# A change to a kernel

A Trainium2 kernel in raw Bass. Each change is traced through the code before it is run; then its result is given, and at the end why.

## The inputs

From the reference program:

~~~python
kernel_name = 'mk_adaln_attn_ffn_d1_seqx_r8_b8c92d'
~~~

The reference program's inputs, by name, type and shape:

~~~text
x: float32 [128, 32, 512]
cond_128: float32 [128, 128]
fside_S_0: float32 [32]
L0_cond_W0: float32 [128, 128]
L0_cond_b0: float32 [128]
L0_cond_W1: float32 [128, 128]
L0_cond_b1: float32 [128]
L0_cond_W2: float32 [128, 8]
L0_cond_b2: float32 [8]
L0_cond_weight: float32 [8, 32, 32, 1]
L0_cond_bias_k: float32 [8, 32]
L0_attn_in_proj_w: float32 [10304, 512]
L0_attn_conv_weight: float32 [6144, 4]
L0_attn_conv_bias: float32 [6144]
L0_attn_dt_bias: float32 [64]
L0_attn_A_log: float32 [64]
L0_attn_D: float32 [64]
L0_attn_norm_weight: float32 [4096]
L0_attn_out_proj_w: float32 [512, 4096]
L0_cond2_weight: float32 [32, 8, 9]
L0_cond2_c_weight: float32 [32, 128]
L0_ffn_qweight: int32 [8, 512, 16]
L0_ffn_lut4: float32 [512, 16]
L0_ffn_lut8: float32 [512, 256]
L0_ffn_bias: float32 [512]
~~~

## The kernel

This version passes the check below. Parts that the changes do not touch are left out, as marked.

~~~python
from contextlib import ExitStack
import concourse.bass as bass
from concourse import mybir
F32 = mybir.dt.float32
F32R = mybir.dt.float32r
I32 = mybir.dt.int32
U8 = mybir.dt.uint8
ALU = mybir.AluOpType
ACT = mybir.ActivationFunctionType
AX = mybir.AxisListType
ds = bass.ds
P = 128
NB, L, DM = 128, 32, 512
TOK = NB * L
BLK = 512
NBLK = TOK // BLK
TT = BLK // P
BT = P // L
KC = DM // P
H, HP, NS, G = 64, 64, 128, 8
INNER = H * HP
GN = G * NS
CONV = INNER + 2 * GN
HG = H // G
GI = INNER // G
CT = GI // P
TAPS = 4
EPS = 1e-5
NEXP = 8
NCODE = 256
OT = DM // P
NIT = G * NBLK
NW4, NW8 = 15, 17
NLOW = 16
KW = 9
R = 4
NQ = (KW - 1 + R - 1) // R + 1
XW = DM + R * (NQ - 1)
CG = 8
NSQ = P
NCBQ = KW * R
MASK_T2 = 64.0 * 64.0 * (1.0 + 2.0 ** -23)
DECAY_FLOOR = -200.0
LOGA_CAP = 85.0
PASSES = ((0, 0), (0, 1), (1, 0))
NCV = 2 + CT
NWC = NCV + CT + KC
SEGB = TT * HG * L // 512
NSTAGE = 4
PREP = 8
PROJ_BANK = (0, 1, 2, 0, 1, 2, 0, 1, 2, 0)
class Shared:
    pass
def stage1(nc, a, sh):
    with ExitStack() as ctx:
        def sb(name, shape, dt=F32):
            return ctx.enter_context(nc.sbuf_tensor(name, shape, dt))
        def sem(name):
            return ctx.enter_context(nc.semaphore(name))
        cond = sb("cond", [NB, 128])
        cond_t = sb("cond_t", [128, NB])
        cw = sb("cw", [L, 128])
        cw_t = sb("cw_t", [128, L])
        w0 = sb("w0", [128, 128])
        w1 = sb("w1", [128, 128])
        b0 = sb("b0", [128, 1])
        b1 = sb("b1", [128, 1])
        w2 = sb("w2", [128, NEXP])
        b2 = sb("b2", [NB, NEXP])
        experts = sb("experts", [NEXP, L * L])
        bias_k = sb("bias_k", [NEXP, L])
        side = sb("side", [NB, L])
        h1 = sb("h1", [128, NB])
        h2 = sb("h2", [128, NB])
        logit = sb("logit", [NB, NEXP])
        nmax = sb("nmax", [NB, 1])
        esum = sb("esum", [NB, 1])
        erec = sb("erec", [NB, 1])
        att = sb("att", [NB, NEXP])
        att_t = sb("att_t", [NEXP, NB])
        agg = sb("agg", [NB, L, L])
        aggb = sb("aggb", [NB, 2, L], F32R)
        ctxb = sb("ctxb", [NB, L])
        mix = sb("mix", [P, NBLK * TT, P])
        aggb_row = sb("aggb_row", [2, TOK], F32R)
        ones_row = sb("ones_row", [2, P], F32R)
        wdt = sb("wdt", [H, DM])
        wdt_t = sb("wdt_t", [P, 2, KC, H], F32R)
        dtb = sb("dtb", [H, 1])
        dt_t = sb("dt_t", [H, TOK])
        sp_e = sb("sp_e", [H, BLK])
        alog = sb("alog", [P, H])
        xb = [sb(f"xb{u}", [P, TT, DM]) for u in range(2)]
        ht = [sb(f"ht_out{u}", [P, 2, KC, BLK], F32R) for u in range(2)]
        qw = sb("qw", [P, OT, 8, 16], I32)
        high_bits = sb("high_bits", [P, 4, OT, DM], U8)
        hi_sum = sb("hi_sum", [P, OT, DM])
        lut4 = sb("lut4", [P, OT, NLOW])
        leaf = [sb(f"leaf4_{n}", [P, DM]) for n in range(3)]
        w4 = sb("w4", [P, OT, DM])
        p_mlp = ctx.enter_context(nc.psum_tensor("p_mlp", [P, 512], F32))
        p_agg = [ctx.enter_context(nc.psum_tensor(f"p_agg{u}", [P, 512], F32)) for u in range(2)]
        p_wdt = ctx.enter_context(nc.psum_tensor("p_wdt", [P, 512], F32))
        p_h = [ctx.enter_context(nc.psum_tensor(f"p_h{u}", [P, 512], F32)) for u in range(2)] + p_agg
        p_dt = [ctx.enter_context(nc.psum_tensor(f"p_dt{u}", [P, 512], F32)) for u in range(2)]
        s_ld = sem("s1_loaded")
        s_q = sem("s1_q_loaded")
        s_const = sem("s1_const")
        s_pe = sem("s1_pe")
        s_act = sem("s1_act")
        s_dve = sem("s1_dve")
# ... lines 112 to 120 left out
        s_dtpos = sem("s1_dtpos")
        s_dtexp = sem("s1_dtexp")
        s_dtsp = sem("s1_dtsp")
        s_dtT = sem("s1_dtT")
        s_dt = sem("s1_dt")
        s_neg = sem("s1_neg")
        s_bits = sem("s1_bits")
        s_lutx = sem("s1_lutx")
        s_w4 = sem("s1_w4")
        with nc.Block() as block:
            @block.sync
            def _(sp):
                small = [(cond[:, :], a["cond_128"]), (cw[:, :], a["L0_cond2_c_weight"]),
                         (w0[:, :], a["L0_cond_W0"]), (w1[:, :], a["L0_cond_W1"]),
                         (b0[:, :], a["L0_cond_b0"].rearrange("(p o) -> p o", o=1)),
                         (b1[:, :], a["L0_cond_b1"].rearrange("(p o) -> p o", o=1)),
                         (w2[:, :], a["L0_cond_W2"]),
                         (b2[:, :], a["L0_cond_b2"].partition_broadcast(NB)),
                         (experts[:, :], a["L0_cond_weight"].rearrange("k o i u -> k (o i u)")),
                         (bias_k[:, :], a["L0_cond_bias_k"]),
                         (side[:, :], a["fside_S_0"].partition_broadcast(NB)),
                         (wdt[:, :], a["L0_attn_in_proj_w"][INNER + CONV:INNER + CONV + H, :]),
                         (dtb[:, :], a["L0_attn_dt_bias"].rearrange("(p o) -> p o", o=1)),
                         (alog[:, :], a["L0_attn_A_log"].partition_broadcast(P))]
                for dst, src in small:
                    sp.dma_start(dst, src).then_inc(s_ld, 16)
                sh.n_small = 16 * len(small)
                x_blk = a["x"].rearrange("b i d -> (b i) d").rearrange("(j t p) d -> j p t d", t=TT, p=P)
                def load_x(j, u):
                    sp.dma_start(xb[u][:, :, :], x_blk[ds(j, 1)].rearrange("o p t d -> p (o t) d")).then_inc(s_x[u], 16)
                for u in range(2):
                    sp.sem_inc(s_hst[u], 16)
                    load_x(u, u)
                sp.wait_ge(s_dve, 11)
                sp.dma_start(sh.agg_d.rearrange("b i o -> b (i o)"), agg[:, :, :].rearrange("b i o -> b (i o)")).then_inc(s_rt, 16)
                sp.dma_start(sh.aggb_d.rearrange("h b o -> b h o"), aggb[:, :, :].bitcast(F32)).then_inc(s_rt, 16)
                sp.dma_start(sh.ctxb_d, ctxb[:, :]).then_inc(s_rt, 16)
                sp.wait_ge(s_rt, 48)
                sp.wait_ge(s_const, 4)
                agg_v = sh.agg_d.rearrange("(t c) i o -> c i t o", c=BT)
                for c in range(BT):
                    sp.dma_start(mix[c * L:(c + 1) * L, :, c * L:(c + 1) * L], agg_v[c]).then_inc(s_mix, 16)
                sp.dma_start(aggb_row[:, :].bitcast(F32), sh.aggb_d.rearrange("h b o -> h (b o)")).then_inc(s_mix, 16)
                with sp.Fori(0, NBLK // 2 - 1) as jj:
                    for u in range(2):
                        sp.wait_ge(s_hp, KC * (2 * jj + u + 1))
                        load_x(2 * jj + u + 2, u)
                        sp.wait_ge(s_lo, KC * (2 * jj + u + 1) + KC)
                        sp.dma_start(sh.h_d[ds(2 * jj + u, 1)].rearrange("o p n -> p (o n)"),
                                     ht[u][:, :, :, :].rearrange("p a k n -> p (a k n)").bitcast(F32)).then_inc(s_hst[u], 16)
                for u in range(2):
                    sp.wait_ge(s_lo, KC * (NBLK - 2 + u + 1) + KC)
                    sp.dma_start(sh.h_d[NBLK - 2 + u], ht[u][:, :, :, :].rearrange("p a k n -> p (a k n)").bitcast(F32)).then_inc(s_hst[u], 16)
                for u in range(2):
                    sp.wait_ge(s_hst[u], 16 * (NBLK // 2) + 16)
                sp.wait_ge(s_w4, NW4 * OT)
                sp.dma_start(sh.w4_d, w4[:, :, :].rearrange("p t i -> p (t i)")).then_inc(s_rt, 16)
                sp.wait_ge(s_rt, 64)
            @block.gpsimd
            def _(pool):
                q_v = a["L0_ffn_qweight"].rearrange("n (t p) w -> t p n w", p=P)
                for t in range(OT):
                    pool.dma_start(qw[:, t, :, :], q_v[t]).then_inc(s_q, 16)
                pool.dma_start(lut4[:, :, :], a["L0_ffn_lut4"].rearrange("(t p) c -> p t c", p=P)).then_inc(s_q, 16)
                pool.dma_start(sh.lut8[:, :, :], a["L0_ffn_lut8"].rearrange("(t p) c -> p t c", p=P)).then_inc(s_q, 16)
                pool.memset(sh.ident[:, :], 0.0).then_inc(s_const, 1)
                pool.memset(ones_row[:, :].bitcast(F32), 1.0).then_inc(s_const, 1)
                pool.wait_ge(s_const, 2)
                pool.affine_select(out=sh.ident[:, :], in_=sh.ident[:, :], compare_op=ALU.not_equal, fill=1.0,
                                   base=0, pattern=[[-1, P]], channel_multiplier=1).then_inc(s_const, 1)
                pool.memset(mix[:, :, :], 0.0).then_inc(s_const, 1)
                pool.iota(sh.code_no[:, :], pattern=[[1, NLOW]], base=0, channel_multiplier=0,
                          allow_small_or_imprecise_dtypes=True).then_inc(s_const, 1)
                pool.memset(sh.mask_cb[:, :], 1.0).then_inc(s_const, 1)
                pool.memset(sh.mask_gt[:, :], 1.0).then_inc(s_const, 1)
                pool.wait_ge(s_const, 7)
                n = 7
                for m, tri in ((sh.mask_cb, "le"), (sh.mask_gt, "gt")):
                    v = m[:, :].rearrange("p (c l) -> p c l", l=L)
                    sel = [(0, [[-L, BT], [0, L]], 1), (L - 1, [[L, BT], [0, L]], -1)]
                    sel.append((0, [[L, BT], [1, L]], -1) if tri == "le" else (-1, [[-L, BT], [-1, L]], 1))
                    for base, pat, cm in sel:
                        pool.affine_select(out=v, in_=v, compare_op=ALU.is_ge, fill=0.0, base=base, pattern=pat,
                                           channel_multiplier=cm).then_inc(s_const, 1)
                        n += 1
                        pool.wait_ge(s_const, n)
                pool.memset(sh.neg_half[:, :], -0.5).then_inc(s_const, 1)
                pool.memset(sh.ones[:, :], 1.0).then_inc(s_const, 1)
            @block.tensor
            def _(pe):
                pe.wait_ge(s_ld, sh.n_small)
                pe.wait_ge(s_const, 4)
                pe.transpose(p_mlp[:, 0:NB], cond[:, :], sh.ident[:, :])
                pe.transpose(p_mlp[:, NB:NB + L], cw[:, :], sh.ident[0:L, 0:L]).then_inc(s_pe, 1)
                for k in range(KC):
                    ins = pe.transpose(p_wdt[:, k * H:(k + 1) * H], wdt[:, k * P:(k + 1) * P], sh.ident[0:H, 0:H])
                ins.then_inc(s_pe, 1)
                pe.wait_ge(s_dve, 2)
                pe.matmul(p_mlp[:, 160:160 + L], cond_t[:, :], cw_t[:, :], start=True, stop=True).then_inc(s_pe, 1)
                pe.matmul(p_mlp[:, 256:256 + NB], w0[:, :], cond_t[:, :], start=True, stop=True).then_inc(s_pe, 1)
                pe.wait_ge(s_act, 2)
                pe.matmul(p_mlp[:, 384:384 + NB], w1[:, :], h1[:, :], start=True, stop=True).then_inc(s_pe, 1)
                pe.wait_ge(s_act, 3)
                pe.matmul(p_mlp[:, 192:192 + NEXP], h2[:, :], w2[:, :], start=True, stop=True).then_inc(s_pe, 1)
                pe.wait_ge(s_dve, 7)
                pe.transpose(p_agg[0][0:NEXP, 0:NB], att[:, :], sh.ident[:, :]).then_inc(s_pe, 1)
                pe.wait_ge(s_dve, 8)
                for u in range(2):
                    pe.matmul(p_agg[u][:, :], att_t[:, :], experts[:, u * 512:(u + 1) * 512], start=True, stop=True)
                pe.matmul(p_mlp[:, 208:208 + L], att_t[:, :], bias_k[:, :], start=True, stop=True).then_inc(s_pe, 1)
                pe.wait_ge(s_mix, 16 * (BT + 1))
                with pe.Fori(0, NBLK // 2) as jj:
                    def mix_chunk(u, k):
                        j = 2 * jj + u
                        pe.wait_ge(s_lo, KC * j + k + 1)
                        for t in range(TT):
                            pe.matmul(p_h[k][:, t * P:(t + 1) * P], xb[u][:, t, k * P:(k + 1) * P],
                                      mix[:, ds(TT * j + t, 1), :].rearrange("p o n -> p (o n)"),
                                      start=(t == 0), stop=False, skip_group_check=True)
                        pe.matmul(p_h[k][:, :], ones_row[:, :], aggb_row[:, ds(BLK * j, BLK)],
                                  start=False, stop=True, skip_group_check=True).then_inc(s_hp, 1)
                    def dt_block(u):
                        j = 2 * jj + u
                        pe.wait_ge(s_lo, KC * (j + 1) + KC)
                        pe.wait_ge(s_dtpos, j + 1)
                        for n, (l, r) in enumerate(PASSES):
                            for k in range(KC):
                                ins = pe.matmul(p_dt[u][0:H, :], wdt_t[:, l, k, :], ht[u][:, r, k, :],
                                                start=(n == 0 and k == 0), stop=(n == 2 and k == KC - 1))
                        ins.then_inc(s_dtp, 1)
                    pe.wait_ge(s_x[0], 16 * jj + 16)
                    for k in range(KC):
                        mix_chunk(0, k)
                    pe.wait_ge(s_x[1], 16 * jj + 16)
                    mix_chunk(1, 0)
                    mix_chunk(1, 1)
                    dt_block(0)
                    mix_chunk(1, 2)
                    mix_chunk(1, 3)
                    dt_block(1)
                pe.wait_ge(s_dtpos, NBLK + 2)
                for j in range(NBLK):
                    pe.wait_ge(s_dtsp, j + 2)
                    pe.wait_ge(s_dt, j + 1)
                    for t in range(TT):
                        ins = pe.transpose(p_dt[j % 2][:, t * H:(t + 1) * H], dt_t[:, j * BLK + t * P:j * BLK + (t + 1) * P], sh.ident[0:H, 0:H])
                    ins.then_inc(s_dtT, 1)
            @block.scalar
            def _(act):
                act.wait_ge(s_pe, 2)
                act.activation(wdt_t[:, 0, :, :].rearrange("p k h -> p (k h)"), p_wdt[:, 0:KC * H], ACT.Copy).then_inc(s_act, 1)
                act.wait_ge(s_pe, 4)
                act.activation(h1[:, :], p_mlp[:, 256:256 + NB], ACT.Gelu, bias=b0[:, :]).then_inc(s_act, 1)
                act.wait_ge(s_pe, 5)
                act.activation(h2[:, :], p_mlp[:, 384:384 + NB], ACT.Gelu, bias=b1[:, :]).then_inc(s_act, 1)
                act.wait_ge(s_dve, 5)
                act.activation(att[:, :], logit[:, :], ACT.Exp, bias=nmax[:, :], accum_out=esum[:, :]).then_inc(s_act, 1)
                act.wait_ge(s_const, 15)
                act.activation(sh.mask_gtr[:, :], sh.mask_gt[:, :], ACT.Copy).then_inc(s_neg, 1)
                act.wait_ge(s_neg, 2)
                act.activation(sh.neg_a[:, :], alog[:, :], ACT.Exp).then_inc(s_neg, 1)
                def softplus_log(j, u):
                    act.wait_ge(s_dtp, j + 1)
                    act.wait_ge(s_dtsp, j + 1)
                    act.activation(sp_e[:, :], p_dt[u][0:H, :], ACT.Abs, bias=dtb[:, :]).then_inc(s_dtabs, 1)
                    act.wait_ge(s_dtabs, j + 1)
                    act.activation(sp_e[:, :], sp_e[:, :], ACT.Exp, scale=-1.0).then_inc(s_dtexp, 1)
                    act.wait_ge(s_dtexp, 2 * j + 1)
                    act.activation(sp_e[:, :], sp_e[:, :], ACT.Ln, bias=1.0).then_inc(s_dtexp, 1)
                def high_pair(jj, first):
                    for u in range(2):
                        act.wait_ge(s_hst[u], 16 * jj + 16)
                        act.wait_ge(s_dtpos, 2 * jj + u + 1)
                        for k in range(KC):
                            act.wait_ge(s_hp, KC * (2 * jj + u) + k + 1)
                            act.activation(ht[u][:, 0, k, :], p_h[k][:, :], ACT.Copy).then_inc(s_hi, 1)
                        if not (first and u == 0):
                            softplus_log(2 * jj + u - 1, 1 - u)
                high_pair(0, True)
                with act.Fori(1, NBLK // 2) as jj:
                    high_pair(jj, False)
                softplus_log(NBLK - 1, 1)
            @block.vector
            def _(dve):
                qbyte = qw[:, :, :, :].rearrange("p t n w -> p (t n w)").bitcast(U8).rearrange(
                    "p (t n w k) -> p n t w k", t=OT, n=8, k=4)
                def take_bits(first, last):
                    for half, planes in enumerate((sh.low_bits, high_bits)):
                        for s in range(first, last):
                            ins = dve.tensor_scalar(planes[:, :, :, :].rearrange("p n t (w s) -> p n t w s", s=32)[:, :, :, :, s],
                                                    qbyte[:, 4 * half:4 * half + 4, :, :, s // 8], s % 8, 1,
                                                    ALU.logical_shift_right, ALU.bitwise_and)
                    ins.then_inc(s_bits, 1)
                dve.sem_inc(s_lo, KC)
                dve.sem_inc(s_dtpos, 2)
                dve.sem_inc(s_dtsp, 1)
                dve.sem_inc(s_dt, 2)
                dve.wait_ge(s_pe, 1)
                dve.tensor_copy(cond_t[:, :], p_mlp[:, 0:NB]).then_inc(s_dve, 1)
                dve.tensor_copy(cw_t[:, :], p_mlp[:, NB:NB + L]).then_inc(s_dve, 1)
                dve.wait_ge(s_act, 1)
                dve.tensor_tensor(wdt_t[:, 1, :, :].rearrange("p k h -> p (k h)"), p_wdt[:, 0:KC * H],
                                  wdt_t[:, 0, :, :].rearrange("p k h -> p (k h)").bitcast(F32), ALU.subtract).then_inc(s_dve, 1)
                dve.wait_ge(s_q, 16 * (OT + 2))
                take_bits(0, 14)
                dve.wait_ge(s_pe, 6)
                dve.tensor_tensor(logit[:, :], p_mlp[:, 192:192 + NEXP], b2[:, :], ALU.add).then_inc(s_dve, 1)
                dve.wait_ge(s_dve, 4)
                dve.tensor_reduce(nmax[:, :], logit[:, :], axis=AX.X, op=ALU.max, negate=True).then_inc(s_dve, 1)
                dve.wait_ge(s_act, 4)
                dve.reciprocal(erec[:, :], esum[:, :]).then_inc(s_dve, 1)
                dve.wait_ge(s_dve, 6)
                dve.tensor_scalar(att[:, :], att[:, :], erec[:, :], None, ALU.mult).then_inc(s_dve, 1)
                dve.wait_ge(s_pe, 7)
                dve.tensor_copy(att_t[:, :], p_agg[0][0:NEXP, 0:NB]).then_inc(s_dve, 1)
                take_bits(14, 32)
                dve.wait_ge(s_pe, 8)
                for u in range(2):
                    half = L // 2
                    dve.tensor_copy(agg[:, :, u * half:(u + 1) * half].rearrange("b i o -> b o i"),
                                    p_agg[u][:, :].rearrange("b (o i) -> b o i", i=L))
                dve.tensor_copy(aggb[:, 0, :], p_mlp[:, 208:208 + L]).then_inc(s_dve, 1)
                dve.tensor_tensor(ctxb[:, :], p_mlp[:, 160:160 + L], side[:, :], ALU.add).then_inc(s_dve, 1)
                dve.wait_ge(s_dve, 9)
                dve.tensor_tensor(aggb[:, 1, :], p_mlp[:, 208:208 + L], aggb[:, 0, :].bitcast(F32), ALU.subtract).then_inc(s_dve, 1)
                dve.wait_ge(s_ld, sh.n_small)
                dve.wait_ge(s_neg, 1)
                dve.tensor_scalar(alog[:, :], alog[:, :], LOGA_CAP, None, ALU.min).then_inc(s_neg, 1)
                for lut in (lut4, sh.lut8):
                    pair = lut[:, :, :].rearrange("p t (c u) -> p t c u", u=2).bitcast(I32)
                    dve.tensor_tensor(pair[:, :, :, 1], pair[:, :, :, 1], pair[:, :, :, 0], ALU.bitwise_xor).then_inc(s_lutx, 1)
                dve.wait_ge(s_bits, 2)
                dve.tensor_scalar(sh.mask0[:, :, :], sh.low_bits[:, 0, :, :], -1.0, None, ALU.mult).then_inc(s_bits, 1)
                dve.scalar_tensor_tensor(hi_sum[:, :, :], high_bits[:, 1, :, :], 2.0, high_bits[:, 0, :, :],
                                         ALU.mult, ALU.add).then_inc(s_bits, 1)
                for b in (2, 3):
                    dve.wait_ge(s_bits, 2 + b)
                    dve.scalar_tensor_tensor((hi_sum if b == 2 else sh.hi)[:, :, :], high_bits[:, b, :, :], float(1 << b), hi_sum[:, :, :],
                                             ALU.mult, ALU.add).then_inc(s_bits, 1)
                dve.wait_ge(s_const, 15)
                dve.tensor_reduce(sh.mask_le[:, :], sh.mask_cb[:, :].rearrange("p (c l) -> p l c", l=L), axis=AX.X,
                                  op=ALU.add).then_inc(s_bits, 1)
                dve.wait_ge(s_neg, 3)
                dve.tensor_scalar(sh.neg_a[:, :], sh.neg_a[:, :], -1.0, None, ALU.mult).then_inc(s_neg, 1)
                dve.wait_ge(s_bits, 7)
                dve.wait_ge(s_lutx, 2)
                def softplus(j, u):
                    blk = dt_t[:, ds(BLK * j, BLK)]
                    dve.wait_ge(s_dtabs, j + 1)
                    dve.tensor_scalar(blk, p_dt[u][0:H, :], dtb[:, :], 0.0, ALU.add, ALU.max).then_inc(s_dtpos, 1)
                    dve.wait_ge(s_dtexp, 2 * j + 2)
                    dve.wait_ge(s_dtpos, j + 3)
                    dve.tensor_tensor(blk, blk, sp_e[:, :], ALU.add).then_inc(s_dtsp, 1)
                def low_pair(jj):
                    def pair(n, dst, done=0):
                        if NW4 * jj + done:
                            dve.wait_ge(s_w4, NW4 * jj + done)
                        dve.tensor_scalar(dst.bitcast(I32), sh.mask0[:, jj, :], lut4[:, jj, 2 * n + 1:2 * n + 2].bitcast(I32),
                                          lut4[:, jj, 2 * n:2 * n + 1].bitcast(I32), ALU.bitwise_and, ALU.bitwise_xor).then_inc(s_w4, 1)
                    def join(b, dst, src, done):
                        dve.wait_ge(s_w4, NW4 * jj + done)
                        dve.copy_predicated(dst, sh.low_bits[:, b, jj, :], src).then_inc(s_w4, 1)
                    def low_part(u, k):
                        dve.wait_ge(s_hi, KC * (2 * jj + u) + k + 1)
                        dve.tensor_tensor(ht[u][:, 1, k, :], p_h[k][:, :], ht[u][:, 0, k, :].bitcast(F32), ALU.subtract).then_inc(s_lo, 1)
                    la, (lb, lc, ld) = w4[:, jj, :], [x[:, :] for x in leaf]
                    low_part(0, 0)
                    pair(0, la)
                    pair(1, lb)
                    low_part(0, 1)
                    pair(2, lc)
# ... lines 392 to 404 left out
                    low_part(1, 1)
                    pair(7, ld, 11)
                    low_part(1, 2)
                    join(1, lc, ld, 12)
                    low_part(1, 3)
                    join(2, lb, lc, 13)
                    softplus(2 * jj, 0)
                    join(3, la, lb, 14)
                for jj in range(NBLK // 2):
                    low_pair(jj)
                softplus(NBLK - 1, 1)
                for j in range(NBLK):
                    dve.wait_ge(s_dtT, j + 1)
                    dve.tensor_copy(sh.dt[:, TT * j:TT * (j + 1), :].rearrange("p t h -> p (t h)"), p_dt[j % 2][:, 0:TT * H]).then_inc(s_dt, 1)
                dve.wait_ge(s_neg, 4)
                dve.wait_ge(s_dt, NBLK + 2)
def stage2(nc, a, sh):
    with ExitStack() as ctx:
        def sb(name, shape, dt=F32):
            return ctx.enter_context(nc.sbuf_tensor(name, shape, dt))
        def sem(name):
            return ctx.enter_context(nc.semaphore(name))
# ... lines 427 to 453 left out
        bank = [ctx.enter_context(nc.psum_tensor(f"bank{n}", [P, 512], F32)) for n in range(8)]
        XT, SEG, CB, YB, OUT, SSQ, NEXT = (3, 4), (5, 7), 6, (6, 7), (2, 3, 4, 5), 6, (5, 1)
# ... lines 456 to 499 left out
        NCP, NDP = 6, 3
        NPJ = NCV + CT
        with nc.Block() as block:
# ... lines 503 to 506 left out
            def load_conv_params(g, queue):
                for lo, n, c0 in ((0, 1, INNER + g * NS), (1, 1, INNER + GN + g * NS), (2, CT, g * GI)):
                    queue.dma_start(cvw[:, lo:lo + n, :], cw[ds(c0, n * P), :].rearrange("(c p) k -> p c k", p=P)).then_inc(s_cvp, 16)
                    queue.dma_start(cvb[:, lo:lo + n], cb[ds(c0, n * P), :].rearrange("(c p) o -> p (c o)", p=P)).then_inc(s_cvp, 16)
            def load_d_norm(g, queue):
# ... lines 512 to 592 left out
            def _(pool):
                pool.sem_inc(s_segr, 2)
                with pool.Fori(0, NIT) as it:
                    for half in range(2):
                        pool.wait_ge(s_adt, 4 * it + 3 + half)
                        pool.wait_ge(s_seg, SEGB * it + SEGB)
                        pool.tensor_tensor(segr[:, half, :, :], adts[:, half, :].bitcast(F32).unsqueeze(2).to_broadcast([P, TT * HG, L]),
                                           sh.mask_le[:, :].unsqueeze(1).to_broadcast([P, TT * HG, L]), ALU.mult).then_inc(s_segr, 1)
                    pool.wait_ge(s_rv, it + 2)
                    pool.tensor_tensor(r[:, :], rv[:, :], sh.neg_half[:, 0:TT], ALU.pow).then_inc(s_r, 1)
# ... lines 603 to 787 left out
                            def pair(n, dst, done):
                                w8_step(done)
                                dve.tensor_scalar(dst.bitcast(I32), sh.mask0[:, wt_tile, :], lut8[:, ds(NLOW * it + 2 * n + 1, 1)],
                                                  lut8[:, ds(NLOW * it + 2 * n, 1)], ALU.bitwise_and, ALU.bitwise_xor).then_inc(s_w8, 1)
                            def join(b, dst, src, done=None):
                                if done is not None:
                                    w8_step(done)
                                    dve.sem_inc(s_w8go, 1)
                                dve.copy_predicated(dst, sh.low_bits[:, b, wt_tile, :], src).then_inc(s_w8, 1)
# ... lines 797 to 903 left out
def stage3(nc, a, sh, out):
    with ExitStack() as ctx:
        def sb(name, shape, dt=F32):
            return ctx.enter_context(nc.sbuf_tensor(name, shape, dt))
        def sem(name):
            return ctx.enter_context(nc.semaphore(name))
# ... lines 910 to 914 left out
        ctxb = sb("ctx_all", [P, TOK])
        bias = sb("bias", [P, DM])
# ... lines 917 to 926 left out
        p_cv = [ctx.enter_context(nc.psum_tensor(f"p_cv{u}", [P, 512], F32)) for u in range(2)]
        p_ss = [ctx.enter_context(nc.psum_tensor(f"p_ss{u}", [P, 512], F32)) for u in range(2)]
        p_y = [[ctx.enter_context(nc.psum_tensor(f"p_y{u}{q}", [P, 512], F32)) for q in range(2)] for u in range(2)]
# ... lines 930 to 1084 left out
            def _(act):
                w_v = a["L0_cond2_weight"].rearrange("(q o) i k -> q i o k", o=CG)
                for s in range(R // 2, R):
                    for q in range(L // CG):
                        lo = s * L + q * CG
                        act.dma_start(cbn[lo:lo + CG, :, :], w_v[q]).then_inc(s_cbn, 16)
                n = 0
                for q in (1, 0):
                    for r in range(R):
                        act.wait_ge(s_wps, n + 1)
                        act.activation(wq[:, q, 0, r, :], p_tr[n % 4][:, :], ACT.Copy).then_inc(s_whi, 1)
                        n += 1
                with act.Fori(0, NBLK) as j:
                    for t in range(TT):
                        act.wait_ge(s_x3, TT * j + t + 3)
                        act.wait_ge(s_y, TT * j + t + 1)
                        act.activation(x3t[:, 0, t, :, :], x3[t % 2][:, :, :], ACT.Copy).then_inc(s_x3hi, 1)
                        act.wait_ge(s_sqs, TT * j + t + 1)
                        act.activation(sq[t % 2][:, :, :], x3[t % 2][:, :, :], ACT.Square).then_inc(s_sq, 1)
# ... lines 1104 to 1175 left out
def build(nc, a, out):
    sh = Shared()
    with ExitStack() as ctx:
        def sb(name, shape, dt=F32):
            return ctx.enter_context(nc.sbuf_tensor(name, shape, dt))
        ctx.enter_context(nc.allow_non_contiguous_dma(reason="parameters laid out by channel, a few KB"))
        sh.ident = sb("ident", [P, P])
        sh.ones = sb("ones", [P, P])
        sh.w8 = sb("w8", [P, OT, DM])
        attn = ctx.enter_context(ExitStack())
        def sb2(name, shape, dt=F32):
            return attn.enter_context(nc.sbuf_tensor(name, shape, dt))
        sh.mask_cb = sb2("mask_cb", [P, P])
        sh.mask_gt = sb2("mask_gt", [P, P])
        sh.mask_gtr = sb2("mask_gtr", [P, P], F32R)
        sh.mask_le = sb2("mask_le", [P, L])
        sh.neg_half = sb2("neg_half", [P, TT])
        sh.code_no = sb2("code_no", [P, NLOW])
        sh.dt = sb2("dt_all", [P, TOK // P, H])
        sh.neg_a = sb2("neg_a", [P, H])
        sh.mask0 = sb2("mask0", [P, OT, DM], I32)
        sh.low_bits = sb2("low_bits", [P, 4, OT, DM], U8)
        sh.hi = sb2("hi_code", [P, OT, DM], U8)
        sh.lut8 = sb2("lut8", [P, OT, NCODE])
        sh.h_d = nc.dram_tensor("h_d", (NBLK, P, 2 * KC * BLK), F32).ap()
        sh.acc_d = nc.dram_tensor("acc_d", (TOK, DM), F32).ap()
        sh.agg_d = nc.dram_tensor("agg_d", (NB, L, L), F32).ap()
        sh.aggb_d = nc.dram_tensor("aggb_d", (2, NB, L), F32).ap()
        sh.ctxb_d = nc.dram_tensor("ctxb_d", (NB, L), F32).ap()
        sh.wt_d = nc.dram_tensor("wt_d", (G, NWC, P, 2 * KC * P), F32).ap()
        sh.w4_d = nc.dram_tensor("w4_d", (P, OT * DM), F32).ap()
# ... lines 1207 to 1210 left out
_INS = ["x", "cond_128", "fside_S_0", "L0_cond_W0", "L0_cond_b0", "L0_cond_W1", "L0_cond_b1", "L0_cond_W2", "L0_cond_b2",
# ... lines 1212 to 1214 left out
def kernel(**inputs):
# ... lines 1216 to 1220 left out
    for name in _INS:
        v = np.ascontiguousarray(inputs[name])
        arrays[f"in_{name}"] = v
        aps[name] = nc.dram_tensor(f"in_{name}", v.shape, mybir.dt.from_np(v.dtype), kind="ExternalInput").ap()
    out = nc.dram_tensor("out_0", (NB, L, DM), F32, kind="ExternalOutput").ap()
# ... lines 1226 to 1229 left out
~~~

## The check

Each version is built for the chip and then run in the instruction-level simulator with its race detector on. The run must end, and the outputs must be finite and agree with the reference within bounds. A version can fail by a data race, a semaphore race, a deadlock, NaN or inf, wrong values, a read of memory that it has not written, or a refusal by the build. The simulator fills memory that was never written with NaN and refuses most reads of bytes that still belong to an earlier tile.

## Change 1, to the kernel above

~~~diff
--- before.py
+++ after.py
@@ -48,6 +48,7 @@
 SEGB = TT * HG * L // 512
 NSTAGE = 4
 PREP = 8
+NLD, NLD2 = 10, 4
 PROJ_BANK = (0, 1, 2, 0, 1, 2, 0, 1, 2, 0)
 class Shared:
     pass
@@ -93,8 +94,8 @@
         xb = [sb(f"xb{u}", [P, TT, DM]) for u in range(2)]
         ht = [sb(f"ht_out{u}", [P, 2, KC, BLK], F32R) for u in range(2)]
         qw = sb("qw", [P, OT, 8, 16], I32)
-        high_bits = sb("high_bits", [P, 4, OT, DM], U8)
-        hi_sum = sb("hi_sum", [P, OT, DM])
+        bits = sb("bits", [P, 8, OT, DM], U8)
+        byte_ones = sb("byte_ones", [P, 4], U8)
         lut4 = sb("lut4", [P, OT, NLOW])
         leaf = [sb(f"leaf4_{n}", [P, DM]) for n in range(3)]
         w4 = sb("w4", [P, OT, DM])
@@ -103,7 +104,9 @@
         p_wdt = ctx.enter_context(nc.psum_tensor("p_wdt", [P, 512], F32))
         p_h = [ctx.enter_context(nc.psum_tensor(f"p_h{u}", [P, 512], F32)) for u in range(2)] + p_agg
         p_dt = [ctx.enter_context(nc.psum_tensor(f"p_dt{u}", [P, 512], F32)) for u in range(2)]
+        p_dtT = [p_mlp, p_wdt]
         s_ld = sem("s1_loaded")
+        s_ld2 = sem("s1_loaded_later")
         s_q = sem("s1_q_loaded")
         s_const = sem("s1_const")
         s_pe = sem("s1_pe")
@@ -127,31 +130,25 @@
         s_bits = sem("s1_bits")
         s_lutx = sem("s1_lutx")
         s_w4 = sem("s1_w4")
+        s_plane = sem("s1_plane")
+        def by_position(plane):
+            return plane.rearrange("p t (w s k) -> p t w k s", s=8, k=4)
         with nc.Block() as block:
             @block.sync
             def _(sp):
-                small = [(cond[:, :], a["cond_128"]), (cw[:, :], a["L0_cond2_c_weight"]),
-                         (w0[:, :], a["L0_cond_W0"]), (w1[:, :], a["L0_cond_W1"]),
-                         (b0[:, :], a["L0_cond_b0"].rearrange("(p o) -> p o", o=1)),
-                         (b1[:, :], a["L0_cond_b1"].rearrange("(p o) -> p o", o=1)),
-                         (w2[:, :], a["L0_cond_W2"]),
-                         (b2[:, :], a["L0_cond_b2"].partition_broadcast(NB)),
-                         (experts[:, :], a["L0_cond_weight"].rearrange("k o i u -> k (o i u)")),
-                         (bias_k[:, :], a["L0_cond_bias_k"]),
-                         (side[:, :], a["fside_S_0"].partition_broadcast(NB)),
-                         (wdt[:, :], a["L0_attn_in_proj_w"][INNER + CONV:INNER + CONV + H, :]),
-                         (dtb[:, :], a["L0_attn_dt_bias"].rearrange("(p o) -> p o", o=1)),
-                         (alog[:, :], a["L0_attn_A_log"].partition_broadcast(P))]
-                for dst, src in small:
+                for dst, src in ((cond[:, :], a["cond_128"]), (w0[:, :], a["L0_cond_W0"]),
+                                 (b0[:, :], a["L0_cond_b0"].rearrange("(p o) -> p o", o=1)),
+                                 (w1[:, :], a["L0_cond_W1"]),
+                                 (b1[:, :], a["L0_cond_b1"].rearrange("(p o) -> p o", o=1)),
+                                 (w2[:, :], a["L0_cond_W2"])):
                     sp.dma_start(dst, src).then_inc(s_ld, 16)
-                sh.n_small = 16 * len(small)
                 x_blk = a["x"].rearrange("b i d -> (b i) d").rearrange("(j t p) d -> j p t d", t=TT, p=P)
                 def load_x(j, u):
                     sp.dma_start(xb[u][:, :, :], x_blk[ds(j, 1)].rearrange("o p t d -> p (o t) d")).then_inc(s_x[u], 16)
                 for u in range(2):
                     sp.sem_inc(s_hst[u], 16)
                     load_x(u, u)
-                sp.wait_ge(s_dve, 11)
+                sp.wait_ge(s_dve, 10)
                 sp.dma_start(sh.agg_d.rearrange("b i o -> b (i o)"), agg[:, :, :].rearrange("b i o -> b (i o)")).then_inc(s_rt, 16)
                 sp.dma_start(sh.aggb_d.rearrange("h b o -> b h o"), aggb[:, :, :].bitcast(F32)).then_inc(s_rt, 16)
                 sp.dma_start(sh.ctxb_d, ctxb[:, :]).then_inc(s_rt, 16)
@@ -178,17 +175,17 @@
                 sp.wait_ge(s_rt, 64)
             @block.gpsimd
             def _(pool):
+                pool.memset(sh.ident[:, :], 0.0).then_inc(s_const, 1)
+                pool.wait_ge(s_const, 1)
+                pool.affine_select(out=sh.ident[:, :], in_=sh.ident[:, :], compare_op=ALU.not_equal, fill=1.0,
+                                   base=0, pattern=[[-1, P]], channel_multiplier=1).then_inc(s_const, 1)
+                pool.memset(ones_row[:, :].bitcast(F32), 1.0).then_inc(s_const, 1)
+                pool.memset(mix[:, :, :], 0.0).then_inc(s_const, 1)
                 q_v = a["L0_ffn_qweight"].rearrange("n (t p) w -> t p n w", p=P)
                 for t in range(OT):
                     pool.dma_start(qw[:, t, :, :], q_v[t]).then_inc(s_q, 16)
                 pool.dma_start(lut4[:, :, :], a["L0_ffn_lut4"].rearrange("(t p) c -> p t c", p=P)).then_inc(s_q, 16)
                 pool.dma_start(sh.lut8[:, :, :], a["L0_ffn_lut8"].rearrange("(t p) c -> p t c", p=P)).then_inc(s_q, 16)
-                pool.memset(sh.ident[:, :], 0.0).then_inc(s_const, 1)
-                pool.memset(ones_row[:, :].bitcast(F32), 1.0).then_inc(s_const, 1)
-                pool.wait_ge(s_const, 2)
-                pool.affine_select(out=sh.ident[:, :], in_=sh.ident[:, :], compare_op=ALU.not_equal, fill=1.0,
-                                   base=0, pattern=[[-1, P]], channel_multiplier=1).then_inc(s_const, 1)
-                pool.memset(mix[:, :, :], 0.0).then_inc(s_const, 1)
                 pool.iota(sh.code_no[:, :], pattern=[[1, NLOW]], base=0, channel_multiplier=0,
                           allow_small_or_imprecise_dtypes=True).then_inc(s_const, 1)
                 pool.memset(sh.mask_cb[:, :], 1.0).then_inc(s_const, 1)
@@ -206,30 +203,39 @@
                         pool.wait_ge(s_const, n)
                 pool.memset(sh.neg_half[:, :], -0.5).then_inc(s_const, 1)
                 pool.memset(sh.ones[:, :], 1.0).then_inc(s_const, 1)
+                pool.memset(byte_ones[:, :], 1).then_inc(s_const, 1)
             @block.tensor
             def _(pe):
-                pe.wait_ge(s_ld, sh.n_small)
-                pe.wait_ge(s_const, 4)
+                pe.wait_ge(s_ld, 16 * NLD)
+                pe.wait_ge(s_const, 2)
                 pe.transpose(p_mlp[:, 0:NB], cond[:, :], sh.ident[:, :])
                 pe.transpose(p_mlp[:, NB:NB + L], cw[:, :], sh.ident[0:L, 0:L]).then_inc(s_pe, 1)
+                pe.wait_ge(s_dve, 2)
+                pe.matmul(p_mlp[:, 256:256 + NB], w0[:, :], cond_t[:, :], start=True, stop=True).then_inc(s_pe, 1)
+                pe.matmul(p_h[0][:, 0:L], cond_t[:, :], cw_t[:, :], start=True, stop=True).then_inc(s_pe, 1)
+                pe.wait_ge(s_act, 1)
+                pe.matmul(p_mlp[:, 384:384 + NB], w1[:, :], h1[:, :], start=True, stop=True).then_inc(s_pe, 1)
+                pe.wait_ge(s_act, 2)
+                pe.matmul(p_mlp[:, 192:192 + NEXP], h2[:, :], w2[:, :], start=True, stop=True).then_inc(s_pe, 1)
+                pe.wait_ge(s_dve, 6)
+                pe.transpose(p_agg[0][0:NEXP, 0:NB], att[:, :], sh.ident[:, :]).then_inc(s_pe, 1)
+                pe.wait_ge(s_dve, 7)
+                for u in range(2):
+                    pe.matmul(p_agg[u][:, :], att_t[:, :], experts[:, u * 512:(u + 1) * 512], start=True, stop=True)
+                pe.matmul(p_mlp[:, 208:208 + L], att_t[:, :], bias_k[:, :], start=True, stop=True).then_inc(s_pe, 1)
+                pe.wait_ge(s_ld2, 16 * NLD2)
                 for k in range(KC):
                     ins = pe.transpose(p_wdt[:, k * H:(k + 1) * H], wdt[:, k * P:(k + 1) * P], sh.ident[0:H, 0:H])
                 ins.then_inc(s_pe, 1)
-                pe.wait_ge(s_dve, 2)
-                pe.matmul(p_mlp[:, 160:160 + L], cond_t[:, :], cw_t[:, :], start=True, stop=True).then_inc(s_pe, 1)
-                pe.matmul(p_mlp[:, 256:256 + NB], w0[:, :], cond_t[:, :], start=True, stop=True).then_inc(s_pe, 1)
-                pe.wait_ge(s_act, 2)
-                pe.matmul(p_mlp[:, 384:384 + NB], w1[:, :], h1[:, :], start=True, stop=True).then_inc(s_pe, 1)
-                pe.wait_ge(s_act, 3)
-                pe.matmul(p_mlp[:, 192:192 + NEXP], h2[:, :], w2[:, :], start=True, stop=True).then_inc(s_pe, 1)
-                pe.wait_ge(s_dve, 7)
-                pe.transpose(p_agg[0][0:NEXP, 0:NB], att[:, :], sh.ident[:, :]).then_inc(s_pe, 1)
-                pe.wait_ge(s_dve, 8)
-                for u in range(2):
-                    pe.matmul(p_agg[u][:, :], att_t[:, :], experts[:, u * 512:(u + 1) * 512], start=True, stop=True)
-                pe.matmul(p_mlp[:, 208:208 + L], att_t[:, :], bias_k[:, :], start=True, stop=True).then_inc(s_pe, 1)
                 pe.wait_ge(s_mix, 16 * (BT + 1))
-                with pe.Fori(0, NBLK // 2) as jj:
+                pe.wait_ge(s_dve, 11)
+                def turn_dt(j, u):
+                    pe.wait_ge(s_dtsp, j + 2)
+                    pe.wait_ge(s_dt, j + 1)
+                    for t in range(TT):
+                        ins = pe.transpose(p_dtT[u][:, t * H:(t + 1) * H], dt_t[:, ds(j * BLK + t * P, P)], sh.ident[0:H, 0:H])
+                    ins.then_inc(s_dtT, 1)
+                def pair_of_blocks(jj, first):
                     def mix_chunk(u, k):
                         j = 2 * jj + u
                         pe.wait_ge(s_lo, KC * j + k + 1)
@@ -255,26 +261,37 @@
                     mix_chunk(1, 0)
                     mix_chunk(1, 1)
                     dt_block(0)
+                    if not first:
+                        turn_dt(2 * jj - 2, 0)
                     mix_chunk(1, 2)
                     mix_chunk(1, 3)
                     dt_block(1)
-                pe.wait_ge(s_dtpos, NBLK + 2)
-                for j in range(NBLK):
-                    pe.wait_ge(s_dtsp, j + 2)
-                    pe.wait_ge(s_dt, j + 1)
-                    for t in range(TT):
-                        ins = pe.transpose(p_dt[j % 2][:, t * H:(t + 1) * H], dt_t[:, j * BLK + t * P:j * BLK + (t + 1) * P], sh.ident[0:H, 0:H])
-                    ins.then_inc(s_dtT, 1)
+                    if not first:
+                        turn_dt(2 * jj - 1, 1)
+                pair_of_blocks(0, True)
+                for jj in range(1, NBLK // 2):
+                    pair_of_blocks(jj, False)
+                turn_dt(NBLK - 2, 0)
+                turn_dt(NBLK - 1, 1)
             @block.scalar
             def _(act):
+                for dst, src in ((cw[:, :], a["L0_cond2_c_weight"]), (b2[:, :], a["L0_cond_b2"].partition_broadcast(NB)),
+                                 (experts[:, :], a["L0_cond_weight"].rearrange("k o i u -> k (o i u)")),
+                                 (bias_k[:, :], a["L0_cond_bias_k"])):
+                    act.dma_start(dst, src).then_inc(s_ld, 16)
+                for dst, src in ((side[:, :], a["fside_S_0"].partition_broadcast(NB)),
+                                 (wdt[:, :], a["L0_attn_in_proj_w"][INNER + CONV:INNER + CONV + H, :]),
+                                 (dtb[:, :], a["L0_attn_dt_bias"].rearrange("(p o) -> p o", o=1)),
+                                 (alog[:, :], a["L0_attn_A_log"].partition_broadcast(P))):
+                    act.dma_start(dst, src).then_inc(s_ld2, 16)
                 act.wait_ge(s_pe, 2)
+                act.activation(h1[:, :], p_mlp[:, 256:256 + NB], ACT.Gelu, bias=b0[:, :]).then_inc(s_act, 1)
+                act.wait_ge(s_pe, 4)
+                act.activation(h2[:, :], p_mlp[:, 384:384 + NB], ACT.Gelu, bias=b1[:, :]).then_inc(s_act, 1)
+                act.wait_ge(s_dve, 4)
+                act.activation(att[:, :], logit[:, :], ACT.Exp, bias=nmax[:, :], accum_out=esum[:, :]).then_inc(s_act, 1)
+                act.wait_ge(s_pe, 8)
                 act.activation(wdt_t[:, 0, :, :].rearrange("p k h -> p (k h)"), p_wdt[:, 0:KC * H], ACT.Copy).then_inc(s_act, 1)
-                act.wait_ge(s_pe, 4)
-                act.activation(h1[:, :], p_mlp[:, 256:256 + NB], ACT.Gelu, bias=b0[:, :]).then_inc(s_act, 1)
-                act.wait_ge(s_pe, 5)
-                act.activation(h2[:, :], p_mlp[:, 384:384 + NB], ACT.Gelu, bias=b1[:, :]).then_inc(s_act, 1)
-                act.wait_ge(s_dve, 5)
-                act.activation(att[:, :], logit[:, :], ACT.Exp, bias=nmax[:, :], accum_out=esum[:, :]).then_inc(s_act, 1)
                 act.wait_ge(s_const, 15)
                 act.activation(sh.mask_gtr[:, :], sh.mask_gt[:, :], ACT.Copy).then_inc(s_neg, 1)
                 act.wait_ge(s_neg, 2)
@@ -296,20 +313,26 @@
                             act.activation(ht[u][:, 0, k, :], p_h[k][:, :], ACT.Copy).then_inc(s_hi, 1)
                         if not (first and u == 0):
                             softplus_log(2 * jj + u - 1, 1 - u)
+                act.wait_ge(s_bits, 1)
+                for b in (1, 2, 3):
+                    act.activation(sh.low_bits[:, b, :, :].rearrange("p t (w k s) -> p t w k s", s=8, k=4), by_position(bits[:, b, :, :]),
+                                   ACT.Copy).then_inc(s_plane, 1)
                 high_pair(0, True)
                 with act.Fori(1, NBLK // 2) as jj:
                     high_pair(jj, False)
                 softplus_log(NBLK - 1, 1)
+                act.wait_ge(s_bits, 6)
+                act.activation(sh.hi[:, :, :].rearrange("p t (w k s) -> p t w k s", s=8, k=4), by_position(bits[:, 4, :, :]),
+                               ACT.Copy).then_inc(s_plane, 1)
             @block.vector
             def _(dve):
-                qbyte = qw[:, :, :, :].rearrange("p t n w -> p (t n w)").bitcast(U8).rearrange(
-                    "p (t n w k) -> p n t w k", t=OT, n=8, k=4)
-                def take_bits(first, last):
-                    for half, planes in enumerate((sh.low_bits, high_bits)):
-                        for s in range(first, last):
-                            ins = dve.tensor_scalar(planes[:, :, :, :].rearrange("p n t (w s) -> p n t w s", s=32)[:, :, :, :, s],
-                                                    qbyte[:, 4 * half:4 * half + 4, :, :, s // 8], s % 8, 1,
-                                                    ALU.logical_shift_right, ALU.bitwise_and)
+                bit_words = bits[:, :, :, :].rearrange("p n t i -> p (n t i)").bitcast(I32)
+                WORDS = OT * DM // 4
+                def take_bits():
+                    v = bit_words.rearrange("p (n t w s) -> p n t w s", n=8, t=OT, s=8)
+                    for s in range(8):
+                        ins = dve.tensor_scalar(v[:, :, :, :, s], qw[:, :, :, :].rearrange("p t n w -> p n t w"), s,
+                                                byte_ones[:, :].bitcast(I32), ALU.logical_shift_right, ALU.bitwise_and)
                     ins.then_inc(s_bits, 1)
                 dve.sem_inc(s_lo, KC)
                 dve.sem_inc(s_dtpos, 2)
@@ -318,52 +341,63 @@
                 dve.wait_ge(s_pe, 1)
                 dve.tensor_copy(cond_t[:, :], p_mlp[:, 0:NB]).then_inc(s_dve, 1)
                 dve.tensor_copy(cw_t[:, :], p_mlp[:, NB:NB + L]).then_inc(s_dve, 1)
-                dve.wait_ge(s_act, 1)
-                dve.tensor_tensor(wdt_t[:, 1, :, :].rearrange("p k h -> p (k h)"), p_wdt[:, 0:KC * H],
-                                  wdt_t[:, 0, :, :].rearrange("p k h -> p (k h)").bitcast(F32), ALU.subtract).then_inc(s_dve, 1)
-                dve.wait_ge(s_q, 16 * (OT + 2))
-                take_bits(0, 14)
+                dve.wait_ge(s_pe, 5)
+                dve.tensor_tensor(logit[:, :], p_mlp[:, 192:192 + NEXP], b2[:, :], ALU.add).then_inc(s_dve, 1)
+                dve.wait_ge(s_dve, 3)
+                dve.tensor_reduce(nmax[:, :], logit[:, :], axis=AX.X, op=ALU.max, negate=True).then_inc(s_dve, 1)
+                dve.wait_ge(s_act, 3)
+                dve.reciprocal(erec[:, :], esum[:, :]).then_inc(s_dve, 1)
+                dve.wait_ge(s_dve, 5)
+                dve.tensor_scalar(att[:, :], att[:, :], erec[:, :], None, ALU.mult).then_inc(s_dve, 1)
                 dve.wait_ge(s_pe, 6)
-                dve.tensor_tensor(logit[:, :], p_mlp[:, 192:192 + NEXP], b2[:, :], ALU.add).then_inc(s_dve, 1)
-                dve.wait_ge(s_dve, 4)
-                dve.tensor_reduce(nmax[:, :], logit[:, :], axis=AX.X, op=ALU.max, negate=True).then_inc(s_dve, 1)
-                dve.wait_ge(s_act, 4)
-                dve.reciprocal(erec[:, :], esum[:, :]).then_inc(s_dve, 1)
-                dve.wait_ge(s_dve, 6)
-                dve.tensor_scalar(att[:, :], att[:, :], erec[:, :], None, ALU.mult).then_inc(s_dve, 1)
+                dve.tensor_copy(att_t[:, :], p_agg[0][0:NEXP, 0:NB]).then_inc(s_dve, 1)
+                dve.wait_ge(s_ld2, 16 * NLD2)
                 dve.wait_ge(s_pe, 7)
-                dve.tensor_copy(att_t[:, :], p_agg[0][0:NEXP, 0:NB]).then_inc(s_dve, 1)
-                take_bits(14, 32)
-                dve.wait_ge(s_pe, 8)
                 for u in range(2):
                     half = L // 2
                     dve.tensor_copy(agg[:, :, u * half:(u + 1) * half].rearrange("b i o -> b o i"),
                                     p_agg[u][:, :].rearrange("b (o i) -> b o i", i=L))
                 dve.tensor_copy(aggb[:, 0, :], p_mlp[:, 208:208 + L]).then_inc(s_dve, 1)
-                dve.tensor_tensor(ctxb[:, :], p_mlp[:, 160:160 + L], side[:, :], ALU.add).then_inc(s_dve, 1)
-                dve.wait_ge(s_dve, 9)
+                dve.tensor_tensor(ctxb[:, :], p_h[0][:, 0:L], side[:, :], ALU.add).then_inc(s_dve, 1)
+                dve.wait_ge(s_dve, 8)
                 dve.tensor_tensor(aggb[:, 1, :], p_mlp[:, 208:208 + L], aggb[:, 0, :].bitcast(F32), ALU.subtract).then_inc(s_dve, 1)
-                dve.wait_ge(s_ld, sh.n_small)
+                dve.wait_ge(s_act, 4)
+                dve.tensor_tensor(wdt_t[:, 1, :, :].rearrange("p k h -> p (k h)"), p_wdt[:, 0:KC * H],
+                                  wdt_t[:, 0, :, :].rearrange("p k h -> p (k h)").bitcast(F32), ALU.subtract).then_inc(s_dve, 1)
                 dve.wait_ge(s_neg, 1)
                 dve.tensor_scalar(alog[:, :], alog[:, :], LOGA_CAP, None, ALU.min).then_inc(s_neg, 1)
+                dve.wait_ge(s_q, 16 * (OT + 2))
                 for lut in (lut4, sh.lut8):
                     pair = lut[:, :, :].rearrange("p t (c u) -> p t c u", u=2).bitcast(I32)
                     dve.tensor_tensor(pair[:, :, :, 1], pair[:, :, :, 1], pair[:, :, :, 0], ALU.bitwise_xor).then_inc(s_lutx, 1)
-                dve.wait_ge(s_bits, 2)
-                dve.tensor_scalar(sh.mask0[:, :, :], sh.low_bits[:, 0, :, :], -1.0, None, ALU.mult).then_inc(s_bits, 1)
-                dve.scalar_tensor_tensor(hi_sum[:, :, :], high_bits[:, 1, :, :], 2.0, high_bits[:, 0, :, :],
-                                         ALU.mult, ALU.add).then_inc(s_bits, 1)
-                for b in (2, 3):
-                    dve.wait_ge(s_bits, 2 + b)
-                    dve.scalar_tensor_tensor((hi_sum if b == 2 else sh.hi)[:, :, :], high_bits[:, b, :, :], float(1 << b), hi_sum[:, :, :],
-                                             ALU.mult, ALU.add).then_inc(s_bits, 1)
-                dve.wait_ge(s_const, 15)
+                dve.wait_ge(s_const, 16)
+                take_bits()
+                dve.wait_ge(s_bits, 1)
+                dve.tensor_scalar(sh.mask0[:, :, :].rearrange("p t (w k s) -> p t w k s", s=8, k=4), by_position(bits[:, 0, :, :]), -1.0, None,
+                                  ALU.mult).then_inc(s_bits, 1)
+                def join_high_bits():
+                    for b in (5, 6, 7):
+                        plane = bit_words[:, b * WORDS:(b + 1) * WORDS]
+                        ins = dve.tensor_scalar(plane, plane, b - 4, None, ALU.logical_shift_left)
+                    ins.then_inc(s_bits, 1)
+                    dve.wait_ge(s_bits, 4)
+                    for b in (4, 6):
+                        plane = bit_words[:, b * WORDS:(b + 1) * WORDS]
+                        ins = dve.tensor_tensor(plane, plane, bit_words[:, (b + 1) * WORDS:(b + 2) * WORDS], ALU.bitwise_or)
+                    ins.then_inc(s_bits, 1)
+                    dve.wait_ge(s_bits, 5)
+                    plane = bit_words[:, 4 * WORDS:5 * WORDS]
+                    dve.tensor_tensor(plane, plane, bit_words[:, 6 * WORDS:7 * WORDS], ALU.bitwise_or).then_inc(s_bits, 1)
                 dve.tensor_reduce(sh.mask_le[:, :], sh.mask_cb[:, :].rearrange("p (c l) -> p l c", l=L), axis=AX.X,
                                   op=ALU.add).then_inc(s_bits, 1)
                 dve.wait_ge(s_neg, 3)
                 dve.tensor_scalar(sh.neg_a[:, :], sh.neg_a[:, :], -1.0, None, ALU.mult).then_inc(s_neg, 1)
-                dve.wait_ge(s_bits, 7)
+                dve.wait_ge(s_bits, 3)
                 dve.wait_ge(s_lutx, 2)
+                dve.wait_ge(s_plane, 3)
+                def keep_dt(j):
+                    dve.wait_ge(s_dtT, j + 1)
+                    dve.tensor_copy(sh.dt[:, TT * j:TT * (j + 1), :].rearrange("p t h -> p (t h)"), p_dtT[j % 2][:, 0:TT * H]).then_inc(s_dt, 1)
                 def softplus(j, u):
                     blk = dt_t[:, ds(BLK * j, BLK)]
                     dve.wait_ge(s_dtabs, j + 1)
@@ -385,6 +419,8 @@
                         dve.tensor_tensor(ht[u][:, 1, k, :], p_h[k][:, :], ht[u][:, 0, k, :].bitcast(F32), ALU.subtract).then_inc(s_lo, 1)
                     la, (lb, lc, ld) = w4[:, jj, :], [x[:, :] for x in leaf]
                     low_part(0, 0)
+                    if jj > 1:
+                        keep_dt(2 * jj - 3)
                     pair(0, la)
                     pair(1, lb)
                     low_part(0, 1)
@@ -405,6 +441,8 @@
                     low_part(1, 1)
                     pair(7, ld, 11)
                     low_part(1, 2)
+                    if jj:
+                        keep_dt(2 * jj - 2)
                     join(1, lc, ld, 12)
                     low_part(1, 3)
                     join(2, lb, lc, 13)
@@ -412,10 +450,11 @@
                     join(3, la, lb, 14)
                 for jj in range(NBLK // 2):
                     low_pair(jj)
+                join_high_bits()
+                keep_dt(NBLK - 3)
                 softplus(NBLK - 1, 1)
-                for j in range(NBLK):
-                    dve.wait_ge(s_dtT, j + 1)
-                    dve.tensor_copy(sh.dt[:, TT * j:TT * (j + 1), :].rearrange("p t h -> p (t h)"), p_dt[j % 2][:, 0:TT * H]).then_inc(s_dt, 1)
+                keep_dt(NBLK - 2)
+                keep_dt(NBLK - 1)
                 dve.wait_ge(s_neg, 4)
                 dve.wait_ge(s_dt, NBLK + 2)
 def stage2(nc, a, sh):
~~~

### Trace

1. The hunks, in order.
 - Constants: NLD=10, NLD2=4.
 - Buffers: `high_bits` and `hi_sum` give way to `bits` [P,8,4,512] U8 and `byte_ones` [P,4] U8. `p_dtT=[p_mlp,p_wdt]`. New semaphores are s_ld2 and s_plane.
 - SP: six loads on s_ld; the s_dve wait drops from 11 to 10.
 - Pool: ident is built first, the q loads come later, and one memset is added (s_const 16).
 - PE: the MLP is reordered, the context product moves to p_h[0], wdt transposes come last, the loop is unrolled, and `turn_dt` goes inside it.
 - ACT: eight loads, renumbered waits, plane copies at the start, and a copy to `sh.hi` at the end.
 - DVE: word-wise `take_bits`, renumbered s_dve, `join_high_bits`, and `keep_dt` inside the loop.

2. Loads. SP issues 6 on s_ld and ACT issues 4: 10×16=160, and PE waits for `16 * NLD`=160, the full total, so a partial count cannot pass. s_ld2 gets 4×16=64, and both PE and DVE wait for all of it. ACT reads b0 and b1 after s_pe 2, behind PE's s_ld wait. ACT reads dtb and alog after s_pe 8, behind PE's s_ld2 wait. DVE reads b2 after s_pe 5, and reads side after its own s_ld2 wait. All initial reads are covered.

3. Pool counts. The ident memset is 1, the select 2, ones_row 3, mix 4, iota 5, the masks 6 and 7, six selects 8..13, neg_half 14, ones 15, byte_ones 16. PE waits for 2, when ident is complete. ones_row is used only after s_mix, which SP feeds after `wait_ge(s_const, 4)`. DVE's new wait for 16 comes before `byte_ones` is read and before `mask_cb` is reduced. ACT's 15 still covers mask_gt.

4. MLP numbering. s_pe: transposes 1, w0 2, context 3, w1 4, w2 5, att transpose 6, agg/bias 7, wdt 8. s_act: h1 1, h2 2, att 3, wdt hi 4. s_dve: cond_t 1, cw_t 2, logit 3, nmax 4, erec 5, att 6, att_t 7, aggb0 8, ctxb 9, aggb1 10, wdt lo 11. Each printed wait names the right producer: ACT's Exp waits s_dve 4, reciprocal waits s_act 3, PE's att transpose waits s_dve 6. SP's 10 covers agg, aggb and ctxb.

5. Do two engines meet in one bank here? While ACT reads p_mlp for h1, PE writes p_h[0], then waits s_act 1 before p_mlp again. While DVE reads p_agg and p_mlp after s_pe 7, PE writes only p_wdt. ACT reads p_wdt after s_pe 8, and DVE reads it after s_act 4. PE waits s_dve 11 before the mix writes p_h[0] or p_agg, and before `turn_dt` writes the reused p_mlp and p_wdt. The Trainium skill's PSUM page makes same-bank accesses by two engines in one quadrant an error; these waits keep them apart.

6. Bit layout. For word w, shifting by s and masking with 0x01010101 puts bit 8k+s in byte k. `bits` stores (w,s,k); `by_position` reads (w,k,s), so the output position is 32w+8k+s, the same as the removed `s // 8`, `s % 8` form. The mask comes from four U8 ones viewed as one I32; the immediate is the shift. In raw-bit mode the Trainium skill's DVE scalar page says a 4-byte pointer scalar keeps its raw bits and a shift is exact. The buffer growth is 4 bytes before padding: 16384+4 replaces 8192+8192. Its own sum with the printed shared buffers is near 193 KB, so space closes.

7. High bits. Planes 5, 6, 7 shift left by 1, 2, 3; each byte is 0 or 1, so nothing crosses a byte. Then 4|=5, 6|=7, 4|=6 gives b4+2b5+4b6+8b7, matching the old sum. s_bits: take 1, mask0 2, mask_le 3, shifts 4, ors 5, last 6. Waits 4 and 5 separate dependent steps, and ACT waits 6. Planes 1..3 pass through ACT, and DVE waits s_plane 3 before the joins. Plane 0 of low_bits is no longer written; the printed joins use 1, 2, 3 and bit 0 is in mask0. Parts of low_pair and stage 2 are left out.

8. Are the new operands legal? `by_position` has four free dimensions, but t and w are mergeable (t step 512 = 16×32 bytes), leaving three: (t w), k, s. The outputs are contiguous. ACT and DVE both read U8 from SBUF. No printed rule refuses them. Whether the builder merges the pair is not shown.

9. Transposes in the loop; NBLK=8.
 - jj=0: no turns or keeps; softplus(0) takes s_dtsp to 2.
 - jj=1: PE `turn_dt(0,0)` needs s_dtsp 2 and s_dt 1 (preset 2). DVE's keep(0) follows low_part(1,2) and waits s_dtT 1. PE issues that turn before mix(1,2) and needs no low_part(1,3) first, so no cycle forms there. turn(1,1) needs s_dtsp 3, from softplus(1).
 - jj=2: low_part(0,0), then keep(1). turn(2,0) needs s_dt 3, already given by keep(0); turn(3,1) needs s_dt 4, given by keep(1).
 - jj=3: keep(3), keep(4).
 - Tail: keep(5) gives s_dt 8; softplus(7) gives s_dtsp 9; turn(6) needs s_dtsp 8 and s_dt 7; turn(7) needs 9 and 8; keep(6) and keep(7) reach 10=NBLK+2.
 The softplus for odd blocks is within lines left out; nothing printed changes it. The removed `s_dtpos, NBLK + 2` wait guarded p_dt against the transposes, which no longer write there.

10. End of the block. ACT's last instruction reads `bits[:, 4]` and writes `sh.hi`, raising s_plane to 4. Does anything wait for that? No printed line waits for s_plane 4. Formerly sh.hi was closed by DVE's wait on s_bits 7. Stage 2 will need hi and may reuse the memory of `bits`. In the printed lines the order then rests on the end of `nc.Block()`. An all-engine barrier of this toolchain drains each engine before the wait, and the Trainium skill's PSUM page says a drain waits for full idleness. If the block ends with such a barrier, the ACT write is complete before stage 2; its exact form is not printed. The old trailing DVE waits on s_neg and s_dt leave some doubt.

11. ACT's wait for s_bits 6 comes after softplus_log(7). DVE reaches join_high_bits after low_pair(3), and its later softplus(7) needs only ACT work issued earlier. No deadlock follows.

12. Weighing. Counts, banks, bit arithmetic and the rolled-in transposes all close. The riskiest access is the final ACT write of `sh.hi`, closed in the printed lines only by the end of the block; if nothing orders it, a data race would be the failure. The printed lines show no certain fault, so a pass is forecast with that reservation.

Verdict before the run: it passes the check (chance of passing: 62 in 100).

### Result

The version passed the check. It also gave the right result on a Trainium2 chip.

## Why change 1 passed

A near version failed with a data race:

~~~text
PsumBankConflict: PSUM bank conflict (core 0): Activation READ(p_mlp) and the earlier PE WRITE(p_mlp) both use PSUM bank 0, partitions 0-31, and nothing orders them: the earlier instruction is PE instruction #4 and engine Activation is only synchronized with PE instructions through #3.
Prior Instruction I-171 :  PE Matmult out=[dt.float32@p_mlp_set+160:[[512, 128], [1, 32]]] in=[dt.float32@cw_t_set:[[32, 128], [1, 32]], dt.float32@cond_t_set:[[128, 128], [1, 128]]] start_tensor_calc=True stop_tensor_calc=True tile_size=(128, 128) tile_position=(0, 0)  update:S[s1_pe]++1
[cut]
~~~

From that version to this one:

~~~diff
--- before.py
+++ after.py
@@ -213,5 +213,5 @@
                 pe.wait_ge(s_dve, 2)
                 pe.matmul(p_mlp[:, 256:256 + NB], w0[:, :], cond_t[:, :], start=True, stop=True).then_inc(s_pe, 1)
-                pe.matmul(p_mlp[:, 160:160 + L], cond_t[:, :], cw_t[:, :], start=True, stop=True).then_inc(s_pe, 1)
+                pe.matmul(p_h[0][:, 0:L], cond_t[:, :], cw_t[:, :], start=True, stop=True).then_inc(s_pe, 1)
                 pe.wait_ge(s_act, 1)
                 pe.matmul(p_mlp[:, 384:384 + NB], w1[:, :], h1[:, :], start=True, stop=True).then_inc(s_pe, 1)
@@ -359,5 +359,5 @@
                                     p_agg[u][:, :].rearrange("b (o i) -> b o i", i=L))
                 dve.tensor_copy(aggb[:, 0, :], p_mlp[:, 208:208 + L]).then_inc(s_dve, 1)
-                dve.tensor_tensor(ctxb[:, :], p_mlp[:, 160:160 + L], side[:, :], ALU.add).then_inc(s_dve, 1)
+                dve.tensor_tensor(ctxb[:, :], p_h[0][:, 0:L], side[:, :], ALU.add).then_inc(s_dve, 1)
                 dve.wait_ge(s_dve, 8)
                 dve.tensor_tensor(aggb[:, 1, :], p_mlp[:, 208:208 + L], aggb[:, 0, :].bitcast(F32), ALU.subtract).then_inc(s_dve, 1)
~~~

The easiest place to break is the context product. It is now issued after the `w0` matmul, while ACT starts as soon as `act.wait_ge(s_pe, 2)` passes and reads `p_mlp[:, 256:256 + NB]` for `h1`. Only the two transposes and `w0` precede that count, so the context matmul is PE's fourth instruction and may run beside the read. Writing it to `p_h[0][:, 0:L]` puts it in another bank.

The near version wrote `p_mlp[:, 160:160 + L]`. Its message names that write, PE instruction #4, with Activation synchronized only through #3. The reader's instruction is cut, but ACT's only other read of `p_mlp`, for `h2`, waits for `s_pe` 4, which lies past instruction #4, so the reader is the `h1` Gelu. Columns 160 to 191 and 256 to 383 are disjoint, yet the same bank and partitions suffice. The message states this, and the Trainium skill's PSUM page says the same of bank and quadrant.

The kernel before the change also used `p_mlp[:, 160:160 + L]`, but issued it before `w0`, and ACT waited for `s_pe` 4, which covered both.

The new place is ordered too. DVE reads `p_h[0]` after `dve.wait_ge(s_pe, 7)`, past the product's count of 3. PE overwrites it with mix chunks only after `pe.wait_ge(s_dve, 11)`, past `ctxb`'s count of 9.

The trace in hindsight. The forecast was right. Step 5 decided it: "While ACT reads p_mlp for h1, PE writes p_h[0]" is exactly the separation that the near version lacked, and its `s_dve` 11 closes the reuse of that bank. Step 12 ranked the last ACT write of `sh.hi` above this bank as the riskiest access, though the near run shows the bank to be the place that broke.

Step 10 rested on a guess about the barrier at the block's end, step 8 on an unprinted merge of dimensions, and step 9 on a left-out odd-block `softplus`. The result shows that the build accepted the operands, that the waits complete, and that no race was found on `sh.hi`. The form of the barrier stays unprinted.

To carry over. When matmuls that share a PSUM bank are reordered, list for each wait of another engine on PE's count which matmuls lie beyond it and ahead of PE's own wait for that engine's read, and check that none of them writes the bank and quadrant being read, even at disjoint columns.
